# A change to a kernel

A Trainium2 kernel in raw Bass. Each change is traced through the code before it is run; then its result is given, and at the end why.

## The inputs

From the reference program:

~~~python
kernel_name = 'mk_adaln_d2_jaxref_r8_5e7a4c'
~~~

The reference program's inputs, by name, type and shape:

~~~text
L0_attn_x: float32 [8, 512, 128]
L0_attn_Wq: float32 [128, 1024]
L0_attn_Wk: float32 [128, 256]
L0_attn_Wv: float32 [128, 256]
L0_attn_Wo: float32 [1024, 128]
L0_ffn_w_gate: float32 [352, 128]
L0_ffn_w_up: float32 [352, 128]
L0_ffn_w_down: float32 [128, 352]
L0_c: float32 [8, 128]
L0_wmod: float32 [128, 768]
L1_attn_Wq: float32 [128, 128]
L1_attn_bq: float32 [128]
L1_attn_Wk: float32 [128, 128]
L1_attn_bk: float32 [128]
L1_attn_Wv: float32 [128, 128]
L1_attn_bv: float32 [128]
L1_attn_Wo: float32 [128, 128]
L1_attn_bo: float32 [128]
L1_attn_rel_bias_table: float32 [32, 16]
L1_attn_grep_W: float32 [8, 8]
L1_attn_grep_b: float32 [8]
L1_attn_grep_a: float32 [1, 16, 1, 1]
L1_ffn_w_gate: float32 [352, 128]
L1_ffn_w_up: float32 [352, 128]
L1_ffn_w_down: float32 [128, 352]
L1_c: float32 [8, 128]
L1_wmod: float32 [128, 768]
~~~

## The kernel

This version passes the check below. Parts that the changes do not touch are left out, as marked.

~~~python
from contextlib import ExitStack
import numpy as np
import concourse.bass as bass
from concourse import mybir
F32 = mybir.dt.float32
BF16 = mybir.dt.bfloat16
FP16 = mybir.dt.float16
I32 = mybir.dt.int32
ALU = mybir.AluOpType
ACT = mybir.ActivationFunctionType
X = mybir.AxisListType.X
B, L, D = 8, 512, 128
QT = L // 128
TILES = B * QT
H0, KV0, DH0 = 16, 4, 64
G0 = H0 // KV0
PAIRS = H0 // 2
LN_EPS = 1e-5
SHIFT = 1024.0
# ... lines 20 to 23 left out
        def tsb(name, shape, dt=F32):
            return ex.enter_context(nc.sbuf_tensor(f"{tag}_{name}", shape, dt))
        def psb(name, shape, dt=F32):
            return ex.enter_context(nc.psum_tensor(f"{tag}_{name}", shape, dt))
        def sem(name):
            return ex.enter_context(nc.semaphore(f"{tag}_{name}"))
# ... lines 30 to 39 left out
        loaded, exped, silu_ok, tr_ok, ct_ok = sem("loaded"), sem("exped"), sem("silu"), sem("tr"), sem("ct")
        mt_ok, bc_ok, bc_used, chain = sem("mt"), sem("bc"), sem("bcu"), sem("chain")
        block = ex.enter_context(nc.Block())
        @block.sync
        def _(sp):
            sp.dma_start(c_sb[:], c).then_inc(loaded, 16)
            sp.dma_start(w[:], wmod).then_inc(loaded, 16)
        @block.scalar
        def _(act):
            act.wait_ge(loaded, 32)
            nc.scalar.activation(e_sb[:], c_sb[:], ACT.Exp, scale=-1.0).then_inc(exped, 1)
            for b in range(B):
                act.wait_ge(bc_ok, b + 1)
                nc.scalar.activation(out_bc[:, b, :, :], pM[:, b % 2, :].rearrange("p (a d) -> p a d", d=D),
                                     ACT.Copy).then_inc(bc_used, 1)
        @block.tensor
        def _(pe):
            pe.wait_ge(silu_ok, 1)
            nc.tensor.transpose(pT[:, 0:B], s_sb[:], ident[0:B, 0:B]).then_inc(tr_ok, 1)
            pe.wait_ge(ct_ok, 2)
            for j in range(2):
                last = nc.tensor.matmul(pT[:, 64 + j * B:64 + (j + 1) * B], w[:, j * D:(j + 1) * D], cT[:],
                                        start=True, stop=True)
            last.then_inc(mt_ok, 1)
            for b in range(B):
                if b >= 2:
                    pe.wait_ge(bc_used, b - 1)
                nc.tensor.matmul(pM[:, b % 2, :], cB[:, b, :], w[:, 2 * D:6 * D],
                                 start=True, stop=True).then_inc(bc_ok, 1)
# ... lines 69 to 152 left out
    job, rope = {}, {}
# ... lines 154 to 164 left out
        def sb(name, shape, dt=F32):
            return ex.enter_context(nc.sbuf_tensor(f"a0_{name}", shape, dt))
        def psb(name, shape, dt=F32):
            return ex.enter_context(nc.psum_tensor(f"a0_{name}", shape, dt))
        def sem(name):
            return ex.enter_context(nc.semaphore(f"a0_{name}"))
# ... lines 171 to 176 left out
        wo = sb("wo", [128, PAIRS, D])
# ... lines 178 to 180 left out
        half = sb("half", [128, QT])
        eps = sb("eps", [128, QT])
        stats = sb("stats", [128, QT, 6])
        mv = sb("mv", [128, QT, 2])
        veps = sb("veps", [128, QT])
        rstd = sb("rstd", [128, QT])
        xhat = sb("xhat", [128, QT, D])
        hT = sb("hT", [D, L])
# ... lines 189 to 205 left out
        wq = probs[:, 0, 0, :, :].rearrange("p h l -> p (h l)")
        wk = probs[:, 0, 1, 0, 0:KV0 * DH0]
        wv = probs[:, 0, 1, 0, KV0 * DH0:2 * KV0 * DH0]
        p_lo = sb("p_lo", [128, 2, QT, 2, L], FP16)
        rsum = sb("rsum", [128, 2, QT])
        o_n = sb("o_n", [128, 2, QT, 128])
        oT = sb("oT", [128, PAIRS, L])
        yg = sb("yg", [128, QT, D])
        ps_s = psb("ps_s", [128, 2, 2, L])
        ps_o = psb("ps_o", [128, 2, 512])
        ps_m = psb("ps_m", [128, 2, 512])
        loaded, ready = sem("loaded"), sem("ready")
        swapped, w_hi_done = sem("swapped"), sem("whi")
        full = [sem("full0"), sem("full1")]
        free = [sem("free0"), sem("free1")]
        ln_stat, ln_agg, ln_eps, ln_rstd, ln_done = (sem(n) for n in ("lnst", "lnag", "lnep", "lnrs", "lnx"))
        ht_done, v_hi_done, v_done = sem("ht"), sem("vhi"), sem("vd")
# ... lines 223 to 230 left out
        block = ex.enter_context(nc.Block())
# ... lines 232 to 600 left out
INNER = 352
KB, NB = D // BLK, INNER // BLK
# ... lines 603 to 610 left out
    eng.tensor_reduce(amax, x, axis=X, op=ALU.max, apply_absolute_value=True)
# ... lines 612 to 618 left out
def ffn_weights(nc, ex, ident, dram, tag, w_gu, w_dn):
    with ExitStack() as e2:
# ... lines 621 to 623 left out
        sc = e2.enter_context(nc.sbuf_tensor(f"{tag}_sc", [128, 3, 6 * KB + NB], F32))
        pt = e2.enter_context(nc.psum_tensor(f"{tag}_pt", [128, 4, 512], F32))
        zeroed, loaded, quantized, turned = (e2.enter_context(nc.semaphore(f"{tag}_{n}"))
                                             for n in ("zeroed", "loaded", "quantized", "turned"))
        block = e2.enter_context(nc.Block())
        wf = w[:].rearrange("p n k -> p (n k)")
        @block.sync
        def _(sp):
            sp.wait_ge(zeroed, 1)
            for a, name in ((0, "w_gate"), (1, "w_up")):
                sp.dma_start(wf[:, 3 * a * D:(3 * a + 2) * D].rearrange("p (t k) -> p t k", k=D),
                             dram[name][0:256, :].rearrange("(t p) k -> p t k", p=128)).then_inc(loaded, 16)
                sp.dma_start(wf[0:96, (3 * a + 2) * D:(3 * a + 3) * D],
                             dram[name][256:INNER, :]).then_inc(loaded, 16)
            sp.dma_start(wf[:, 6 * D:], dram["w_down"]).then_inc(loaded, 16)
# ... lines 639 to 657 left out
        def _(pe):
            pe.wait_ge(quantized, 1)
            for a in range(2):
                for k, (k0, rows) in enumerate(K_TILES):
                    src = wf[0:rows, (3 * a + k) * D:(3 * a + k + 1) * D]
                    nc.tensor.transpose(pt[:, a, k0:k0 + rows], src, ident[0:rows, 0:rows])
            for k, (k0, rows) in enumerate(K_TILES):
                last = nc.tensor.transpose(pt[0:rows, 2, k * D:(k + 1) * D], wf[:, 6 * D + k0:6 * D + k0 + rows],
                                           ident[:])
            last.then_inc(turned, 1)
        @block.scalar
        def _(act):
            act.wait_ge(turned, 1)
            for a in range(2):
                nc.scalar.activation(w_gu[:, a * INNER:(a + 1) * INNER], pt[:, a, 0:INNER], ACT.Copy)
            for k, (k0, rows) in enumerate(K_TILES):
                nc.scalar.activation(w_dn[0:rows, k, :], pt[0:rows, 2, k * D:(k + 1) * D], ACT.Copy)
def ffn(nc, x_sb, mod_bc, ident, dram, tag):
    with ExitStack() as ex:
        def sb(name, shape, dt=F32):
            return ex.enter_context(nc.sbuf_tensor(f"{tag}_{name}", shape, dt))
        def psb(name, shape):
            return ex.enter_context(nc.psum_tensor(f"{tag}_{name}", shape, F32))
        def sem(name):
            return ex.enter_context(nc.semaphore(f"{tag}_{name}"))
# ... lines 683 to 685 left out
        stats = sb("stats", [128, QT, 6])
        mv = sb("mv", [128, QT, 2])
        veps = sb("veps", [128, QT])
        negm = sb("negm", [128, QT])
        rstd = sb("rstd", [128, QT])
        shift = sb("shift", [128, QT])
        consts = sb("consts", [128, 3, QT])
        xhat = sb("xhat", [128, QT, D])
# ... lines 694 to 699 left out
        sig = sb("sig", [128, 2, INNER])
# ... lines 701 to 706 left out
        yg = sb("yg", [128, QT, D])
        ps_h = psb("ps_h", [D, QT * 128])
        ps_gu = psb("ps_gu", [128, 2, 2, 512])
        ps_t = psb("ps_t", [128, 2, 512])
        ps_y = psb("ps_y", [128, QT, D])
# ... lines 712 to 715 left out
        block = ex.enter_context(nc.Block())
        def has(g):
            return 0 <= g < B
        STEPS = range(-2, B + 1)
        @block.tensor
        def _(pe):
# ... lines 722 to 731 left out
            def turn(g, half):
# ... lines 733 to 735 left out
                for t in range(2):
                    n0 = (2 * half + t) * INNER
                    for k, (k0, rows) in enumerate(K_TILES):
                        dst = ps_t[0:rows, k // 2, (k % 2) * 256 + t * 128:(k % 2) * 256 + (t + 1) * 128]
# ... lines 740 to 769 left out
        def _(act):
# ... lines 771 to 773 left out
            for i in STEPS:
# ... lines 775 to 795 left out
                if has(i + 2):
                    act.wait_ge(rstd_ok, i + 3)
                    x = x_sb[:, QT * (i + 2):QT * (i + 3), :]
                    for t in range(QT):
                        nc.scalar.activation(xhat[:, t, :], x[:, t, :], ACT.Identity, bias=shift[:, t:t + 1],
                                             scale=rstd[:, t:t + 1]).then_inc(xhat_ok, 1)
        @block.vector
        def _(dve):
# ... lines 804 to 819 left out
            def negated_round(r, c):
                flat = "p n k -> p (n k)"
# ... lines 822 to 826 left out
            for i in STEPS:
                if has(i):
                    hidden(i, 0)
                if has(i + 1):
# ... lines 831 to 835 left out
                    nc.vector.drain()
# ... lines 837 to 844 left out
                if has(i):
                    nc.vector.drain()
# ... lines 847 to 849 left out
                if has(i + 2):
# ... lines 851 to 853 left out
                    nc.vector.drain()
                    for t in range(QT):
                        last = nc.vector.bn_aggr(mv[:, t, :], stats[:, t, :])
                    last.then_inc(agg, 1)
                if has(i - 1):
                    g = i - 1
                    x = x_sb[:, QT * g:QT * (g + 1), :]
                    dve.wait_ge(y_full, 2 * g + 2)
                    nc.vector.tensor_tensor(yg[:], ps_y[:], mod_bc[:, g:g + 1, 3, :].to_broadcast([128, QT, D]),
                                            ALU.mult).then_inc(y_read, 1)
                    nc.vector.drain()
                    nc.vector.tensor_tensor(x, x, yg[:], ALU.add)
                if has(i):
                    dve.wait_ge(c2_ok, i + 1)
                    negated_round(r2, c2).then_inc(n2_ok, 1)
        @block.gpsimd
        def _(pool):
            nc.gpsimd.memset(consts[:, 0, :], -0.5)
            nc.gpsimd.memset(consts[:, 1, :], LN_EPS)
            nc.gpsimd.memset(consts[:, 2, :], 0.0)
            nc.gpsimd.drain()
            for i in STEPS:
                if has(i - 1):
                    g = i - 1
                    pool.wait_ge(n2_ok, g + 1)
                    if g >= 1:
                        pool.wait_ge(t_full, 2 * g)
                    nc.gpsimd.tensor_tensor(q2[:], r2[:], s2[:, 1, :].unsqueeze(2).to_broadcast([128, QT * NB, BLK]),
                                            ALU.mult).then_inc(q2_ok, 1)
                if has(i + 1):
                    g = i + 1
                    pool.wait_ge(n1_ok, g + 1)
                    if g >= 1:
                        pool.wait_ge(hT_full, g)
                    nc.gpsimd.tensor_tensor(q1[:], r1[:], s1[:, 1, :].unsqueeze(2).to_broadcast([128, QT * KB, BLK]),
                                            ALU.mult).then_inc(q1_ok, 1)
                if has(i + 2):
                    g = i + 2
                    pool.wait_ge(agg, g + 1)
                    nc.gpsimd.tensor_tensor(veps[:], mv[:, :, 1], consts[:, 1, :], ALU.add)
                    nc.gpsimd.tensor_tensor(negm[:], consts[:, 2, :], mv[:, :, 0], ALU.subtract)
                    nc.gpsimd.drain()
                    if g >= 1:
                        pool.wait_ge(xhat_ok, QT * g)
                    nc.gpsimd.tensor_tensor(rstd[:], veps[:], consts[:, 0, :], ALU.pow)
                    nc.gpsimd.drain()
                    nc.gpsimd.tensor_tensor(shift[:], negm[:], rstd[:], ALU.mult).then_inc(rstd_ok, 1)
H1, DH1 = 16, 8
# ... lines 902 to 1170 stand in the diff
            return ex.enter_context(nc.sbuf_tensor(name, shape, dt))
        x_sb = sb("x_sb", [128, TILES, D])
        ident = sb("ident", [128, 128])
        modT = sb("modT", [D, 2, B])
        mod_bc = sb("mod_bc", [128, B, 4, D])
        with ExitStack() as e2:
            x_in = e2.enter_context(nc.semaphore("x_in"))
            block = e2.enter_context(nc.Block())
            @block.sync
            def _(sp):
                sp.dma_start(ident[:], t["ident"]).then_inc(x_in, 16)
                sp.dma_start(x_sb[:], t["x"].rearrange("b (t p) d -> p (b t) d", p=128)).then_inc(x_in, 16)
                sp.wait_ge(x_in, 32)
        modulation(nc, ex, sb, t["c0"], t["wmod0"], modT, mod_bc, ident, "m0")
        layer0_attention(nc, x_sb, modT, mod_bc, ident, dict(
            wq=t["wq0"], wk=t["wk0"], wv=t["wv0"], wo=t["wo0"], cos=t["cos"], sin=t["sin"]))
        ffn(nc, x_sb, mod_bc, ident, dict(w_gate=t["wg0"], w_up=t["wu0"], w_down=t["wd0"]), "f0")
        modulation(nc, ex, sb, t["c1"], t["wmod1"], modT, mod_bc, ident, "m1")
        layer1_attention(nc, x_sb, modT, mod_bc, ident, dict(
            wq=t["wq1"], wk=t["wk1"], wv=t["wv1"], wo=t["wo1"], bq=t["bq1"], bk=t["bk1"], bv=t["bv1"], bo=t["bo1"],
            table=t["table"], gw=t["gw"], gb=t["gb"], ga=t["ga"], mask=t["mask"]))
        ffn(nc, x_sb, mod_bc, ident, dict(w_gate=t["wg1"], w_up=t["wu1"], w_down=t["wd1"]), "f1")
        with ExitStack() as e2:
            stored = e2.enter_context(nc.semaphore("stored"))
            block = e2.enter_context(nc.Block())
            @block.sync
            def _(sp):
                sp.dma_start(out.rearrange("b (t p) d -> p (b t) d", p=128), x_sb[:]).then_inc(stored, 16)
                sp.wait_ge(stored, 16)
NAMES = {
    "x": "L0_attn_x", "wq0": "L0_attn_Wq", "wk0": "L0_attn_Wk", "wv0": "L0_attn_Wv", "wo0": "L0_attn_Wo",
    "c0": "L0_c", "wmod0": "L0_wmod", "wg0": "L0_ffn_w_gate", "wu0": "L0_ffn_w_up", "wd0": "L0_ffn_w_down",
    "wq1": "L1_attn_Wq", "wk1": "L1_attn_Wk", "wv1": "L1_attn_Wv", "wo1": "L1_attn_Wo",
    "bq1": "L1_attn_bq", "bk1": "L1_attn_bk", "bv1": "L1_attn_bv", "bo1": "L1_attn_bo",
    "table": "L1_attn_rel_bias_table", "gw": "L1_attn_grep_W", "gb": "L1_attn_grep_b", "ga": "L1_attn_grep_a",
# ... lines 1206 to 1217 left out
def kernel(**inputs):
# ... lines 1219 to 1222 left out
    arrays["gw"] = np.ascontiguousarray(np.tile(arrays["gw"].T, (H1, 1)))
# ... lines 1224 to 1230 left out
~~~

## The check

Each version is built for the chip and then run in the instruction-level simulator with its race detector on. The run must end, and the outputs must be finite and agree with the reference within bounds. A version can fail by a data race, a semaphore race, a deadlock, NaN or inf, wrong values, a read of memory that it has not written, or a refusal by the build. The simulator fills memory that was never written with NaN and refuses most reads of bytes that still belong to an earlier tile. The race detector takes semaphore waits and drains, with what follows from them, as order. Queue order serves between TensorE's matmuls and transposes, except in the row-tile case below; on another engine it does not order a compute instruction's write after an earlier compute instruction's read, whatever the distance. It also counts as data races, when nothing orders them, two engines on one PSUM bank and 32-partition quadrant, reads included; two matmuls from different row tiles of one tiling mode into one bank and quadrant; and two Pool instructions in which different Q7 cores both read or both write the same 16 partitions, the cores being counted from each operand's start partition. A wait on an engine's compute instruction covers its earlier compute instructions. Most reads of SBUF or PSUM bytes last written under another tensor's name are refused, padding included.

## Change 1, to the kernel above

~~~diff
--- before.py
+++ after.py
@@ -902,269 +902,432 @@
 NBUCK = 32
 NG = 2 * H1
 NW = 3 * D + NG
+HB = B // 2
+def layer1_weights(nc, ex, mod_bc, ident, dram, tag, w_all, b_hl, wo_g, bo_hl, bias, grep_a):
+    with ExitStack() as e2:
+        def tsb(name, shape, dt=F32):
+            return e2.enter_context(nc.sbuf_tensor(f"{tag}_{name}", shape, dt))
+        w = tsb("w", [D, 4, D])
+        gw = tsb("gw", [D, 8])
+        gws = tsb("gws", [D, 2])
+        gm = tsb("gm", [D, NG])
+        mask = tsb("mask", [D, H1])
+        bq = tsb("bq", [D, 1])
+        gb = tsb("gb", [1, 8])
+        gbs = tsb("gbs", [1, 2])
+        bo = tsb("bo", [1, D])
+        b_all = tsb("b_all", [1, NW])
+        b_lo = tsb("b_lo", [1, NW], FP16)
+        bo_g = tsb("bo_g", [1, B * D])
+        bo_lo = tsb("bo_lo", [1, B * D], FP16)
+        table = tsb("table", [128, NBUCK, H1])
+        pt = e2.enter_context(nc.psum_tensor(f"{tag}_pt", [D, 512], F32))
+        pg = e2.enter_context(nc.psum_tensor(f"{tag}_pg", [D, 512], F32))
+        loaded, masked, turned, biased, b_hi_ok, lo_ok, moved = (
+            e2.enter_context(nc.semaphore(f"{tag}_{n}"))
+            for n in ("loaded", "masked", "turned", "biased", "bhi", "lo", "moved"))
+        block = e2.enter_context(nc.Block())
+        LOADS = 14
+        scale = DH1 ** -0.5
+        @block.sync
+        def _(sp):
+            loads = [(w[:, k, :], dram[n]) for k, n in enumerate(("wq", "wk", "wv", "wo"))]
+            loads += [(mask[:], dram["mask"]), (bq[:], dram["bq"].rearrange("(p o) -> p o", o=1)),
+                      (gb[:], dram["gb"].rearrange("(o n) -> o n", o=1)),
+                      (table[:].rearrange("p n h -> p (n h)"),
+                       dram["table"].rearrange("(o n) h -> o (n h)", o=1).to_broadcast([128, NBUCK * H1])),
+                      (grep_a[:], dram["ga"].rearrange("a h b c -> a (h b c)").to_broadcast([128, H1])),
+                      (bo[:], dram["bo"].rearrange("(o n) -> o n", o=1))]
+            loads += [(b_all[:, k * D:(k + 1) * D], dram[n].rearrange("(o n) -> o n", o=1))
+                      for k, n in enumerate(("bq", "bk", "bv"))]
+            loads += [(gw[:], dram["gw"])]
+            assert len(loads) == LOADS
+            for dst, src in loads:
+                sp.dma_start(dst, src).then_inc(loaded, 16)
+            sp.wait_ge(lo_ok, 1)
+            sp.dma_start(b_hl[1:2, :], b_lo[:]).then_inc(moved, 16)
+            sp.dma_start(bo_hl[1:2, :], bo_lo[:]).then_inc(moved, 16)
+            sp.wait_ge(moved, 32)
+        @block.gpsimd
+        def _(pool):
+            pool.wait_ge(loaded, LOADS * 16)
+            flat = bias[:].rearrange("p t s h -> p (t s) h")
+            for rel in range(1 - B, B):
+                row = -rel if rel <= 0 else NBUCK // 2 + rel
+                n = B - abs(rel)
+                first = rel if rel >= 0 else -rel * B
+                nc.gpsimd.tensor_copy(flat[:, first:first + (n - 1) * (B + 1) + 1:B + 1, :],
+                                      table[:, row:row + 1, :].to_broadcast([128, n, H1]))
+        @block.vector
+        def _(dve):
+            dve.wait_ge(loaded, LOADS * 16)
+            nc.vector.tensor_reduce(gws[:], gw[:].rearrange("p (c j) -> p c j", c=2), axis=X, op=ALU.add)
+            nc.vector.tensor_reduce(gbs[:], gb[:].rearrange("p (c j) -> p c j", c=2), axis=X, op=ALU.add)
+            nc.vector.drain()
+            for c in range(2):
+                last = nc.vector.tensor_scalar(gm[:, c * H1:(c + 1) * H1], mask[:], gws[:, c:c + 1], None, ALU.mult)
+            last.then_inc(masked, 1)
+            nc.vector.tensor_tensor(bo_g[:].rearrange("o (b d) -> o b d", d=D), mod_bc[0:1, :, 0, :],
+                                    bo[:].unsqueeze(1).to_broadcast([1, B, D]), ALU.mult)
+            dve.wait_ge(turned, 1)
+            nc.vector.tensor_tensor(b_all[:, 3 * D:NW].rearrange("o (c h) -> o c h", c=2),
+                                    pg[0:1, 64:64 + NG].rearrange("o (c h) -> o c h", c=2),
+                                    gbs[:].unsqueeze(2).to_broadcast([1, 2, H1]), ALU.add)
+            nc.vector.tensor_scalar(b_all[:, 0:D], b_all[:, 0:D], scale, None, ALU.mult)
+            nc.vector.drain()
+            nc.vector.tensor_copy(b_hl[0:1, :], b_all[:])
+            nc.vector.tensor_copy(bo_hl[0:1, :], bo_g[:])
+            nc.vector.drain()
+            nc.vector.tensor_tensor(b_lo[:], b_all[:], b_hl[0:1, :], ALU.subtract)
+            nc.vector.tensor_tensor(bo_lo[:], bo_g[:], bo_hl[0:1, :], ALU.subtract).then_inc(lo_ok, 1)
+            nc.vector.tensor_copy(w_all[:, 3 * D:NW], pg[:, 0:NG])
+            nc.vector.tensor_tensor(wo_g[:], pg[:, 2 * D:3 * D].unsqueeze(1).to_broadcast([D, B, D]),
+                                    mod_bc[:, :, 0, :], ALU.mult)
+        @block.scalar
+        def _(act):
+            act.wait_ge(turned, 1)
+            nc.scalar.activation(w_all[:, 0:D], pt[:, 0:D], ACT.Copy, scale=scale)
+            nc.scalar.activation(w_all[:, D:3 * D], pt[:, D:3 * D], ACT.Copy)
+        @block.tensor
+        def _(pe):
+            pe.wait_ge(masked, 1)
+            for k in range(3):
+                nc.tensor.transpose(pt[:, k * D:(k + 1) * D], w[:, k, :], ident[:])
+            nc.tensor.transpose(pg[:, 2 * D:3 * D], w[:, 3, :], ident[:])
+            nc.tensor.matmul(pg[:, 0:NG], w[:, 0, :], gm[:], start=True, stop=True)
+            nc.tensor.matmul(pg[0:1, 64:64 + NG], bq[:], gm[:], start=True, stop=True).then_inc(turned, 1)
 def layer1_attention(nc, x_sb, modT, mod_bc, ident, dram):
     tag = "a1"
     with ExitStack() as ex:
         def sb(name, shape, dt=F32):
             return ex.enter_context(nc.sbuf_tensor(f"{tag}_{name}", shape, dt))
+        def psb(name, shape):
+            return ex.enter_context(nc.psum_tensor(f"{tag}_{name}", shape, F32))
         def sem(name):
             return ex.enter_context(nc.semaphore(f"{tag}_{name}"))
         w_all = sb("w_all", [D, NW])
-        b_all = sb("b_all", [1, NW])
-        wo = sb("wo", [D, D])
-        bo = sb("bo", [1, D])
-        ones = sb("ones", [1, 128])
+        b_hl = sb("b_hl", [2, NW], FP16)
+        wo_g = sb("wo_g", [D, B, D])
+        bo_hl = sb("bo_hl", [2, B * D], FP16)
+        ones = sb("ones", [2, 128], FP16)
         bias = sb("bias", [128, B, B, H1])
         grep_a = sb("grep_a", [128, H1])
-        with ExitStack() as e2:
-            def tsb(name, shape):
-                return e2.enter_context(nc.sbuf_tensor(f"{tag}_{name}", shape, F32))
-            w = tsb("w", [D, 4, D])
-            gw = tsb("gw", [D, 8])
-            gws = tsb("gws", [D, 2])
-            gm = tsb("gm", [D, NG])
-            mask = tsb("mask", [D, H1])
-            bq = tsb("bq", [D, 1])
-            gb = tsb("gb", [1, 8])
-            gbs = tsb("gbs", [1, 2])
-            table = tsb("table", [128, NBUCK, H1])
-            pt = e2.enter_context(nc.psum_tensor(f"{tag}_pt", [D, 512], F32))
-            pg = e2.enter_context(nc.psum_tensor(f"{tag}_pg", [D, 512], F32))
-            loaded, masked, turned, done = (e2.enter_context(nc.semaphore(f"{tag}_{n}"))
-                                            for n in ("loaded", "masked", "turned", "done"))
-            block = e2.enter_context(nc.Block())
-            LOADS = 14
-            @block.sync
-            def _(sp):
-                loads = [(w[:, k, :], dram[n]) for k, n in enumerate(("wq", "wk", "wv", "wo"))]
-                loads += [(mask[:], dram["mask"]), (bq[:], dram["bq"].rearrange("(p o) -> p o", o=1)),
-                          (gb[:], dram["gb"].rearrange("(o n) -> o n", o=1)),
-                          (table[:].rearrange("p n h -> p (n h)"),
-                           dram["table"].rearrange("(o n) h -> o (n h)", o=1).to_broadcast([128, NBUCK * H1])),
-                          (grep_a[:], dram["ga"].rearrange("a h b c -> a (h b c)").to_broadcast([128, H1])),
-                          (bo[:], dram["bo"].rearrange("(o n) -> o n", o=1))]
-                loads += [(b_all[:, k * D:(k + 1) * D], dram[n].rearrange("(o n) -> o n", o=1))
-                          for k, n in enumerate(("bq", "bk", "bv"))]
-                loads += [(gw[:], dram["gw"])]
-                assert len(loads) == LOADS
-                for dst, src in loads:
-                    sp.dma_start(dst, src).then_inc(loaded, 16)
-            @block.vector
-            def _(dve):
-                nc.vector.memset(ones[:], 1.0)
-                dve.wait_ge(loaded, LOADS * 16)
-                nc.vector.tensor_reduce(gws[:], gw[:].rearrange("p (c j) -> p c j", c=2), axis=X, op=ALU.add)
-                nc.vector.tensor_reduce(gbs[:], gb[:].rearrange("p (c j) -> p c j", c=2), axis=X, op=ALU.add)
-                nc.vector.drain()
-                for c in range(2):
-                    last = nc.vector.tensor_scalar(gm[:, c * H1:(c + 1) * H1], mask[:], gws[:, c:c + 1], None, ALU.mult)
-                last.then_inc(masked, 1)
-                flat = bias[:].rearrange("p t s h -> p (t s) h")
-                for rel in range(1 - B, B):
-                    row = -rel if rel <= 0 else NBUCK // 2 + rel
-                    n = B - abs(rel)
-                    first = rel if rel >= 0 else -rel * B
-                    nc.vector.tensor_copy(flat[:, first:first + (n - 1) * (B + 1) + 1:B + 1, :],
-                                          table[:, row:row + 1, :].to_broadcast([128, n, H1]))
-                dve.wait_ge(turned, 1)
-                nc.vector.tensor_copy(w_all[:, 0:3 * D], pt[:, 0:3 * D])
-                nc.vector.tensor_copy(wo[:], pt[:, 3 * D:4 * D])
-                nc.vector.tensor_copy(w_all[:, 3 * D:NW], pg[:, 0:NG])
-                nc.vector.tensor_tensor(b_all[:, 3 * D:NW].rearrange("o (c h) -> o c h", c=2),
-                                        pg[0:1, 64:64 + NG].rearrange("o (c h) -> o c h", c=2),
-                                        gbs[:].unsqueeze(2).to_broadcast([1, 2, H1]), ALU.add)
-            @block.tensor
-            def _(pe):
-                pe.wait_ge(masked, 1)
-                for k in range(4):
-                    nc.tensor.transpose(pt[:, k * D:(k + 1) * D], w[:, k, :], ident[:])
-                nc.tensor.matmul(pg[:, 0:NG], w[:, 0, :], gm[:], start=True, stop=True)
-                nc.tensor.matmul(pg[0:1, 64:64 + NG], bq[:], gm[:], start=True, stop=True).then_inc(turned, 1)
-        stats = sb("stats", [128, B, 6])
-        mv = sb("mv", [128, B, 2])
+        layer1_weights(nc, ex, mod_bc, ident, dram, tag, w_all, b_hl, wo_g, bo_hl, bias, grep_a)
+        stats = sb("stats", [128, 2, B, 6])
+        mv = sb("mv", [128, 2, B, 2])
         veps = sb("veps", [128, B])
-        rstd = sb("rstd", [128, B])
-        consts = sb("consts", [128, 2, B])
+        negm = sb("negm", [128, B])
+        rstd = sb("rstd", [128, 2, B])
+        shift = sb("shift", [128, 2, B])
+        consts = sb("consts", [128, 3, B])
         xhat = sb("xhat", [128, B, D])
         hT = sb("hT", [D, B, 128])
-        qkvg = sb("qkvg", [128, B, NW])
-        eg = sb("eg", [128, B, 2, H1])
+        qkvg = sb("qkvg", [128, 2, B, NW])
+        sig = sb("sig", [128, 2, B, 2, H1])
         gate = sb("gate", [128, B, H1])
         gbias = sb("gbias", [128, B, B, H1])
-        N_PROD = 4
-        prod = sb("prod", [128, N_PROD, B, D])
+        s_prod = sb("s_prod", [128, B, B, D])
+        p_prod = sb("p_prod", [128, B, B, D])
         score = sb("score", [128, B, B, H1])
         mx = sb("mx", [128, B, H1])
-        prob = sb("prob", [128, B, B, H1])
+        prob = sb("prob", [128, HB, B, H1])
         den = sb("den", [128, B, H1])
+        rden = sb("rden", [128, B, H1])
         o_n = sb("o_n", [128, B, D])
         oT = sb("oT", [D, B, 128])
-        yg = sb("yg", [128, B, D])
-        ps_h = ex.enter_context(nc.psum_tensor(f"{tag}_ps_h", [D, B, 128], F32))
-        ps_q = ex.enter_context(nc.psum_tensor(f"{tag}_ps_q", [128, 2, 512], F32))
-        ps_o = ex.enter_context(nc.psum_tensor(f"{tag}_ps_o", [128, B, D], F32))
-        ps_y = ex.enter_context(nc.psum_tensor(f"{tag}_ps_y", [128, B, D], F32))
-        (agg, rstd_ok, xhat_ok, h_full, h_read, q_full, q_read, eg_ok, s_mul_pool, s_mul_dve, s_sum, score_ok, prob_ok,
-         p_mul_pool, p_mul_dve, p_sum, on_ok, o_full, o_read, y_full, qkv_used) = (
-            sem(n) for n in "agg rstd xhat hf hr qf qr eg smp smd ss sc pr pmp pmd ps on of or yf qu".split())
+        ps_q = psb("ps_q", [128, HB, D])
+        ps_p = psb("ps_p", [128, HB, B, H1])
+        ps_o = psb("ps_o", [128, B, D])
+        ps_r = psb("ps_r", [128, 2, 512])
+        ready, agg, rstd_ok, xhat_ok, ht_ok, q_ok, kvg_ok, sig_ok, gate_ok, gbias_ok = (
+            sem(n) for n in ("ready", "agg", "rstd", "xhat", "ht", "q", "kvg", "sig", "gate", "gbias"))
+        s_mul_pool, s_mul_dve, s_sum, score_ok, prob_ok = (sem(n) for n in ("smp", "smd", "ssum", "score", "prob"))
+        p_mul_pool, p_mul_dve, p_sum, on_ok, ot_ok, x_ok = (sem(n) for n in ("pmp", "pmd", "psum", "on", "ot", "xok"))
+        full = [sem("full0"), sem("full1")]
+        free = [sem("free0"), sem("free1")]
         block = ex.enter_context(nc.Block())
-        ON_POOL = [1, 3, 6]
-        NP_, ND_ = len(ON_POOL), B - len(ON_POOL)
-        def before(t, mine):
-            return sum(u < t for u in mine)
-        ON_DVE = [t for t in range(B) if t not in ON_POOL]
-        def x_tiles(i):
-            return x_sb[:].rearrange("p (b q) d -> p b q d", q=QT)[:, :, bass.ds(i, 1), :].rearrange(
-                "p b q d -> p b (q d)")
-        def score_product(eng, t):
-            return eng.tensor_tensor(prod[:, t % N_PROD, :, :], qkvg[:, t:t + 1, 0:D].to_broadcast([128, B, D]),
-                                     qkvg[:, :, D:2 * D], ALU.mult)
-        def value_product(eng, t):
-            return eng.tensor_tensor(prod[:, t % N_PROD, :, :].rearrange("p s (h d) -> p s h d", d=DH1),
-                                     prob[:, t, :, :].unsqueeze(3).to_broadcast([128, B, H1, DH1]),
-                                     qkvg[:, :, 2 * D:3 * D].rearrange("p s (h d) -> p s h d", d=DH1), ALU.mult)
+        def has(r):
+            return 0 <= r < QT
+        job = {}
+        def number(*key):
+            job[key] = len(job)
+        for r in range(-1, QT + 1):
+            if has(r + 1):
+                for half in range(2):
+                    number("HT", r + 1, half)
+                for b in range(HB):
+                    number("KVG", r + 1, b)
+            if has(r - 1):
+                for half in range(2):
+                    number("OT", r - 1, half)
+            if has(r + 1):
+                for b in range(HB, B):
+                    number("KVG", r + 1, b)
+            if has(r - 1):
+                for half in range(2):
+                    number("Y", r - 1, half)
+        def bank_of(*key):
+            return ps_r[:, job[key] % 2, :]
+        def wait_full(eng, *key):
+            n = job[key]
+            eng.wait_ge(full[n % 2], n // 2 + 1)
+        def wait_free(eng, *key):
+            n = job[key]
+            if n >= 2:
+                eng.wait_ge(free[n % 2], n // 2)
+        def columns(b):
+            return slice(D, NW) if b < HB else slice(0, NW)
+        def x_tiles(r, b0=0, b1=B):
+            return x_sb[:].rearrange("p (b q) d -> p b q d", q=QT)[:, b0:b1, r, :]
         @block.tensor
         def _(pe):
-            with pe.Fori(0, QT) as i:
-                def after(s, n, per):
-                    pe.wait_ge(s, i * per + n)
-                after(xhat_ok, 1, 1)
-                for b in range(B):
-                    last = nc.tensor.transpose(ps_h[:, b, :], xhat[:, b, :], ident[:])
-                last.then_inc(h_full, 1)
-                for b in range(B):
-                    after(h_read, b + 1, B)
-                    if b >= 2:
-                        after(q_read, b - 1, B)
-                    nc.tensor.matmul(ps_q[:, b % 2, 0:NW], hT[:, b, :], w_all[:], start=True, stop=False)
-                    nc.tensor.matmul(ps_q[:, b % 2, 0:NW], ones[:], b_all[:], start=False, stop=True).then_inc(q_full, 1)
-                for t in range(B):
-                    mine, s = (ON_POOL, p_mul_pool) if t in ON_POOL else (ON_DVE, p_mul_dve)
-                    after(s, before(t, mine) + 1, len(mine))
-                    for k in range(B):
-                        last = nc.tensor.matmul(ps_o[:, t, :], ident[:], prod[:, t % N_PROD, k, :],
-                                                start=(k == 0), stop=(k == B - 1))
-                    last.then_inc(p_sum, 1)
-                after(on_ok, 1, 1)
-                for t in range(B):
-                    last = nc.tensor.transpose(ps_y[:, t, :], o_n[:, t, :], ident[:])
-                last.then_inc(o_full, 1)
-                after(o_read, 1, 1)
-                for t in range(B):
-                    nc.tensor.matmul(ps_y[:, t, :], oT[:, t, :], wo[:], start=True, stop=False)
-                    last = nc.tensor.matmul(ps_y[:, t, :], ones[:], bo[:], start=False, stop=True)
-                last.then_inc(y_full, 1)
+            pe.wait_ge(ready, 1)
+            def turn_in(r):
+                pe.wait_ge(xhat_ok, B * (r + 1))
+                for half in range(2):
+                    wait_free(pe, "HT", r, half)
+                    for k in range(HB):
+                        last = nc.tensor.transpose(bank_of("HT", r, half)[:, k * 128:(k + 1) * 128],
+                                                   xhat[:, half * HB + k, :], ident[:])
+                    last.then_inc(full[job["HT", r, half] % 2], 1)
+            def project(r, b):
+                wait_free(pe, "KVG", r, b)
+                pe.wait_ge(ht_ok, B * r + b + 1)
+                cols = columns(b)
+                out = bank_of("KVG", r, b)[:, 0:cols.stop - cols.start]
+                nc.tensor.matmul(out, hT[:, b, :], w_all[:, cols], start=True, stop=False)
+                nc.tensor.matmul(out, ones[:], b_hl[:, cols], start=False,
+                                 stop=True).then_inc(full[job["KVG", r, b] % 2], 1)
+            for r in range(-1, QT + 1):
+                if has(r + 1):
+                    turn_in(r + 1)
+                    for b in range(HB):
+                        project(r + 1, b)
+                if has(r - 1):
+                    pe.wait_ge(on_ok, r)
+                    for half in range(2):
+                        wait_free(pe, "OT", r - 1, half)
+                        for k in range(HB):
+                            last = nc.tensor.transpose(bank_of("OT", r - 1, half)[:, k * 128:(k + 1) * 128],
+                                                       o_n[:, half * HB + k, :], ident[:])
+                        last.then_inc(full[job["OT", r - 1, half] % 2], 1)
+                if has(r + 1):
+                    for b in range(HB, B):
+                        project(r + 1, b)
+                if has(r - 1):
+                    for half in range(2):
+                        wait_free(pe, "Y", r - 1, half)
+                        bank = bank_of("Y", r - 1, half)
+                        pe.wait_ge(ot_ok, 2 * (r - 1) + half + 1)
+                        nc.tensor.matmul(bank, ones[:], bo_hl[:, half * HB * D:(half + 1) * HB * D],
+                                         start=True, stop=False)
+                        for k in range(HB):
+                            last = nc.tensor.matmul(bank[:, k * D:(k + 1) * D], oT[:, half * HB + k, :],
+                                                    wo_g[:, half * HB + k, :], start=False, stop=(k == HB - 1))
+                        last.then_inc(full[job["Y", r - 1, half] % 2], 1)
+                if has(r + 1):
+                    if r >= 0:
+                        pe.wait_ge(s_mul_dve, HB * (r + 1))
+                    nc.tensor.matmul(ps_q[:].rearrange("p b d -> p (b d)"), ones[:],
+                                     b_hl[:, 0:D].unsqueeze(1).to_broadcast([2, HB, D]), start=True, stop=False)
+                    for b in range(HB):
+                        last = nc.tensor.matmul(ps_q[:, b, :], hT[:, b, :], w_all[:, 0:D], start=False,
+                                                stop=(b == HB - 1))
+                    last.then_inc(q_ok, 1)
+                if has(r):
+                    if r >= 1:
+                        pe.wait_ge(on_ok, r)
+                    for k in range(HB):
+                        for t, s in ((k, p_mul_dve), (HB + k, p_mul_pool)):
+                            pe.wait_ge(s, HB * r + k + 1)
+                            for j in range(B):
+                                last = nc.tensor.matmul(ps_o[:, t, :], ident[:], p_prod[:, t, j, :],
+                                                        start=(j == 0), stop=(j == B - 1))
+                            last.then_inc(p_sum, 1)
         @block.scalar
         def _(act):
-            with act.Fori(0, QT) as i:
-                def after(s, n, per):
-                    act.wait_ge(s, i * per + n)
-                after(h_full, 1, 1)
+            def normalise(r):
+                act.wait_ge(rstd_ok, r + 1)
+                if r >= 1:
+                    wait_full(act, "HT", r - 1, 1)
                 for b in range(B):
-                    nc.scalar.activation(hT[:, b, :], ps_h[:, b, :], ACT.Identity, bias=modT[:, 0, b:b + 1],
-                                         scale=modT[:, 1, b:b + 1]).then_inc(h_read, 1)
-                for b in range(B):
-                    after(q_full, b + 1, B)
-                    nc.scalar.activation(qkvg[:, b, :], ps_q[:, b % 2, 0:NW], ACT.Copy).then_inc(q_read, 1)
-                after(q_read, B, B)
-                nc.scalar.activation(eg[:].rearrange("p b c h -> p b (c h)"), qkvg[:, :, 3 * D:NW], ACT.Exp,
-                                     scale=-1.0).then_inc(eg_ok, 1)
-                after(score_ok, 1, 1)
-                nc.scalar.activation(prob[:], score[:], ACT.Exp).then_inc(prob_ok, 1)
-                after(o_full, 1, 1)
-                nc.scalar.activation(oT[:], ps_y[:], ACT.Copy).then_inc(o_read, 1)
+                    nc.scalar.activation(xhat[:, b, :], x_sb[:, QT * b + r, :], ACT.Identity,
+                                         bias=shift[:, r % 2, b:b + 1], scale=rstd[:, r % 2, b:b + 1]
+                                         ).then_inc(xhat_ok, 1)
+            def modulate(r):
+                if r >= 1:
+                    act.wait_ge(q_ok, r)
+                for half in range(2):
+                    wait_full(act, "HT", r, half)
+                    for k in range(HB):
+                        b = half * HB + k
+                        last = nc.scalar.activation(hT[:, b, :], bank_of("HT", r, half)[:, k * 128:(k + 1) * 128],
+                                                    ACT.Identity, bias=modT[:, 0, b:b + 1],
+                                                    scale=modT[:, 1, b:b + 1]).then_inc(ht_ok, 1)
+                    last = nc.scalar.drain()
+                    last.then_inc(free[job["HT", r, half] % 2], 1)
+            def keep(r, b):
+                wait_full(act, "KVG", r, b)
+                if b == 0 and r >= 2:
+                    act.wait_ge(p_mul_pool, HB * (r - 1))
+                    act.wait_ge(p_mul_dve, HB * (r - 1))
+                cols = columns(b)
+                nc.scalar.activation(qkvg[:, r % 2, b, cols], bank_of("KVG", r, b)[:, 0:cols.stop - cols.start],
+                                     ACT.Copy).then_inc(free[job["KVG", r, b] % 2], 1)
+            for r in range(-1, QT + 1):
+                if has(r + 1):
+                    normalise(r + 1)
+                    modulate(r + 1)
+                    for b in range(HB):
+                        keep(r + 1, b)
+                if has(r - 1):
+                    if r >= 2:
+                        wait_full(act, "Y", r - 2, 1)
+                    for half in range(2):
+                        wait_full(act, "OT", r - 1, half)
+                        nc.scalar.activation(oT[:, half * HB:(half + 1) * HB, :].rearrange("p b n -> p (b n)"),
+                                             bank_of("OT", r - 1, half), ACT.Copy).then_inc(ot_ok, 1)
+                if has(r + 1):
+                    for b in range(HB, B):
+                        keep(r + 1, b)
+                    nc.scalar.drain().then_inc(kvg_ok, 1)
+                    if r >= 1:
+                        act.wait_ge(gate_ok, r)
+                    nc.scalar.activation(sig[:, (r + 1) % 2, :, :, :].rearrange("p b c h -> p b (c h)"),
+                                         qkvg[:, (r + 1) % 2, :, 3 * D:NW], ACT.Sigmoid).then_inc(sig_ok, 1)
+                if has(r):
+                    act.wait_ge(score_ok, r + 1)
+                    if r >= 1:
+                        act.wait_ge(p_mul_dve, HB * r)
+                        act.wait_ge(p_mul_pool, HB * r)
+                    nc.scalar.activation(ps_p[:], score[:, 0:HB, :, :], ACT.Exp).then_inc(prob_ok, 1)
+                    nc.scalar.activation(prob[:], score[:, HB:B, :, :], ACT.Exp).then_inc(prob_ok, 1)
         @block.gpsimd
         def _(pool):
             nc.gpsimd.memset(consts[:, 0, :], -0.5)
             nc.gpsimd.memset(consts[:, 1, :], LN_EPS)
+            nc.gpsimd.memset(consts[:, 2, :], 0.0)
             nc.gpsimd.drain()
-            with pool.Fori(0, QT) as i:
-                def after(s, n, per):
-                    pool.wait_ge(s, i * per + n)
-                after(agg, 1, 1)
-                nc.gpsimd.tensor_tensor(veps[:], mv[:, :, 1], consts[:, 1, :], ALU.add)
+            def spread(r):
+                pool.wait_ge(agg, r + 1)
+                nc.gpsimd.tensor_tensor(veps[:], mv[:, r % 2, :, 1], consts[:, 1, :], ALU.add)
+                nc.gpsimd.tensor_tensor(negm[:], consts[:, 2, :], mv[:, r % 2, :, 0], ALU.subtract)
                 nc.gpsimd.drain()
-                nc.gpsimd.tensor_tensor(rstd[:], veps[:], consts[:, 0, :], ALU.pow).then_inc(rstd_ok, 1)
-                after(q_read, B, B)
-                for t in ON_POOL:
-                    if t >= N_PROD:
-                        after(s_sum, t - N_PROD + 1, B)
-                    score_product(nc.gpsimd, t).then_inc(s_mul_pool, 1)
-                after(prob_ok, 1, 1)
-                for t in ON_POOL:
-                    if t >= N_PROD:
-                        after(p_sum, t - N_PROD + 1, B)
-                    value_product(nc.gpsimd, t).then_inc(p_mul_pool, 1)
+                if r >= 2:
+                    pool.wait_ge(xhat_ok, B * (r - 1))
+                nc.gpsimd.tensor_tensor(rstd[:, r % 2, :], veps[:], consts[:, 0, :], ALU.pow)
+                nc.gpsimd.drain()
+                nc.gpsimd.tensor_tensor(shift[:, r % 2, :], negm[:], rstd[:, r % 2, :], ALU.mult).then_inc(rstd_ok, 1)
+                nc.gpsimd.drain()
+            spread(0)
+            spread(1)
+            for r in range(QT):
+                pool.wait_ge(kvg_ok, r + 1)
+                if r >= 1:
+                    pool.wait_ge(s_sum, B * r)
+                for t in range(HB, B):
+                    nc.gpsimd.tensor_tensor(s_prod[:, t, :, :],
+                                            qkvg[:, r % 2, t:t + 1, 0:D].to_broadcast([128, B, D]),
+                                            qkvg[:, r % 2, :, D:2 * D], ALU.mult).then_inc(s_mul_pool, 1)
+                pool.wait_ge(gate_ok, r + 1)
+                nc.gpsimd.tensor_tensor(gbias[:], gate[:].unsqueeze(2).to_broadcast([128, B, B, H1]), bias[:],
+                                        ALU.mult).then_inc(gbias_ok, 1)
+                if has(r + 2):
+                    spread(r + 2)
+                pool.wait_ge(prob_ok, 2 * (r + 1))
+                for t in range(HB, B):
+                    if r >= 1:
+                        pool.wait_ge(p_sum, B * r)
+                    nc.gpsimd.tensor_tensor(p_prod[:, t, :, :].rearrange("p s (h d) -> p s h d", d=DH1),
+                                            prob[:, t - HB, :, :].unsqueeze(3).to_broadcast([128, B, H1, DH1]),
+                                            qkvg[:, r % 2, :, 2 * D:3 * D].rearrange("p s (h d) -> p s h d", d=DH1),
+                                            ALU.mult).then_inc(p_mul_pool, 1)
         @block.vector
         def _(dve):
-            with dve.Fori(0, QT) as i:
-                def after(s, n, per):
-                    dve.wait_ge(s, i * per + n)
-                x = x_tiles(i)
+            nc.vector.memset(ones[:], 1.0).then_inc(ready, 1)
+            def statistics(r):
+                if r >= 2:
+                    dve.wait_ge(rstd_ok, r - 1)
                 for b in range(B):
-                    nc.vector.bn_stats(stats[:, b, :], x[:, b, :])
+                    nc.vector.bn_stats(stats[:, r % 2, b, :], x_sb[:, QT * b + r, :])
                 nc.vector.drain()
                 for b in range(B):
-                    last = nc.vector.bn_aggr(mv[:, b, :], stats[:, b, :])
+                    last = nc.vector.bn_aggr(mv[:, r % 2, b, :], stats[:, r % 2, b, :])
                 last.then_inc(agg, 1)
-                after(rstd_ok, 1, 1)
-                for b in range(B):
-                    last = nc.vector.tensor_scalar(xhat[:, b, :], x[:, b, :], mv[:, b, 0:1], rstd[:, b:b + 1],
-                                                   ALU.subtract, ALU.mult)
-                last.then_inc(xhat_ok, 1)
-                after(eg_ok, 1, 1)
-                nc.vector.tensor_scalar(eg[:], eg[:], 1.0, None, ALU.add)
+            def score_sum(t, per, n):
+                s, value = (s_mul_dve, per * HB + t + 1) if t < HB else (s_mul_pool, per * HB + t - HB + 1)
+                dve.wait_ge(s, value)
+                nc.vector.tensor_reduce(score[:, t, :, :].rearrange("p s h -> p (s h)"),
+                                        s_prod[:, t, :, :].rearrange("p s (h d) -> p (s h) d", d=DH1),
+                                        axis=X, op=ALU.add).then_inc(s_sum, 1)
+            def normalise_out(r):
+                dve.wait_ge(p_sum, B * (r + 1))
+                if r >= 1:
+                    wait_full(dve, "OT", r - 1, 1)
+                nc.vector.tensor_tensor(o_n[:].rearrange("p t (h d) -> p t h d", d=DH1),
+                                        ps_o[:].rearrange("p t (h d) -> p t h d", d=DH1),
+                                        rden[:].unsqueeze(3).to_broadcast([128, B, H1, DH1]),
+                                        ALU.mult).then_inc(on_ok, 1)
+            def residual(r):
+                for half in range(2):
+                    wait_full(dve, "Y", r, half)
+                    x = x_tiles(r, half * HB, (half + 1) * HB)
+                    nc.vector.tensor_tensor(x, bank_of("Y", r, half).rearrange("p (b d) -> p b d", d=D), x,
+                                            ALU.add).then_inc(free[job["Y", r, half] % 2], 1)
+            statistics(0)
+            statistics(1)
+            for r in range(QT):
+                dve.wait_ge(sig_ok, r + 1)
+                if r >= 1:
+                    dve.wait_ge(gbias_ok, r)
+                nc.vector.tensor_tensor(gate[:], sig[:, r % 2, :, 1, :],
+                                        grep_a[:].unsqueeze(1).to_broadcast([128, B, H1]), ALU.mult)
                 nc.vector.drain()
-                nc.vector.reciprocal(eg[:], eg[:])
-                nc.vector.drain()
-                nc.vector.tensor_tensor(gate[:], eg[:, :, 1, :], grep_a[:].unsqueeze(1).to_broadcast([128, B, H1]),
-                                        ALU.mult)
-                nc.vector.drain()
-                nc.vector.scalar_tensor_tensor(out=gate[:], in0=gate[:], scalar=-1.0, in1=eg[:, :, 0, :],
+                nc.vector.scalar_tensor_tensor(out=gate[:], in0=gate[:], scalar=-1.0, in1=sig[:, r % 2, :, 0, :],
                                                op0=ALU.add, op1=ALU.mult)
                 nc.vector.drain()
-                nc.vector.tensor_scalar(gate[:], gate[:], 2.0, None, ALU.add)
-                nc.vector.drain()
-                nc.vector.tensor_tensor(gbias[:], gate[:].unsqueeze(2).to_broadcast([128, B, B, H1]), bias[:], ALU.mult)
-                for t in range(B + 1):
-                    if t < B and t in ON_DVE:
-                        if t >= N_PROD:
-                            after(s_sum, t - N_PROD + 1, B)
-                        score_product(nc.vector, t).then_inc(s_mul_dve, 1)
-                    if t >= 1:
-                        u = t - 1
-                        mine, s = (ON_POOL, s_mul_pool) if u in ON_POOL else (ON_DVE, s_mul_dve)
-                        after(s, before(u, mine) + 1, len(mine))
-                        nc.vector.tensor_reduce(score[:, u, :, :].rearrange("p s h -> p (s h)"),
-                                                prod[:, u % N_PROD, :, :].rearrange("p s (h d) -> p (s h) d", d=DH1),
-                                                axis=X, op=ALU.add).then_inc(s_sum, 1)
-                after(s_sum, B, B)
+                nc.vector.tensor_scalar(gate[:], gate[:], 2.0, None, ALU.add).then_inc(gate_ok, 1)
+                dve.wait_ge(kvg_ok, r + 1)
+                dve.wait_ge(q_ok, r + 1)
+                for k in range(HB):
+                    nc.vector.tensor_tensor(s_prod[:, k, :, :], ps_q[:, k:k + 1, :].to_broadcast([128, B, D]),
+                                            qkvg[:, r % 2, :, D:2 * D], ALU.mult).then_inc(s_mul_dve, 1)
+                    if k >= 1:
+                        score_sum(k - 1, r, k)
+                    if k == 2 and has(r - 1):
+                        normalise_out(r - 1)
+                score_sum(HB - 1, r, 0)
+                for k in range(HB):
+                    score_sum(HB + k, r, 0)
+                if has(r - 1):
+                    residual(r - 1)
+                dve.wait_ge(gbias_ok, r + 1)
+                dve.wait_ge(s_sum, B * (r + 1))
                 flat = "p t s h -> p (t s h)"
-                nc.vector.scalar_tensor_tensor(out=score[:].rearrange(flat), in0=score[:].rearrange(flat),
-                                               scalar=DH1 ** -0.5, in1=gbias[:].rearrange(flat),
-                                               op0=ALU.mult, op1=ALU.add)
+                nc.vector.tensor_tensor(score[:].rearrange(flat), score[:].rearrange(flat), gbias[:].rearrange(flat),
+                                        ALU.add)
                 nc.vector.drain()
                 nc.vector.tensor_reduce(mx[:], score[:].rearrange("p t s h -> p t h s"), axis=X, op=ALU.max)
                 nc.vector.drain()
                 nc.vector.tensor_tensor(score[:], score[:], mx[:].unsqueeze(2).to_broadcast([128, B, B, H1]),
                                         ALU.subtract).then_inc(score_ok, 1)
-                after(prob_ok, 1, 1)
-                nc.vector.tensor_reduce(den[:], prob[:].rearrange("p t s h -> p t h s"), axis=X, op=ALU.add)
-                for t in ON_DVE:
-                    if t >= N_PROD:
-                        after(p_sum, t - N_PROD + 1, B)
-                    value_product(nc.vector, t).then_inc(p_mul_dve, 1)
-                nc.vector.reciprocal(den[:], den[:])
+                if has(r + 2):
+                    statistics(r + 2)
+                dve.wait_ge(prob_ok, 2 * (r + 1))
+                for k in range(HB):
+                    if r >= 1:
+                        dve.wait_ge(p_sum, B * (r - 1) + 2 * k + 1)
+                    nc.vector.tensor_tensor(p_prod[:, k, :, :].rearrange("p s (h d) -> p s h d", d=DH1),
+                                            ps_p[:, k, :, :].unsqueeze(3).to_broadcast([128, B, H1, DH1]),
+                                            qkvg[:, r % 2, :, 2 * D:3 * D].rearrange("p s (h d) -> p s h d", d=DH1),
+                                            ALU.mult).then_inc(p_mul_dve, 1)
+                nc.vector.tensor_reduce(den[:, 0:HB, :], ps_p[:].rearrange("p t s h -> p t h s"), axis=X, op=ALU.add)
+                nc.vector.tensor_reduce(den[:, HB:B, :], prob[:].rearrange("p t s h -> p t h s"), axis=X, op=ALU.add)
                 nc.vector.drain()
-                after(p_sum, B, B)
-                nc.vector.tensor_tensor(o_n[:].rearrange("p t (h d) -> p t h d", d=DH1),
-                                        ps_o[:].rearrange("p t (h d) -> p t h d", d=DH1),
-                                        den[:].unsqueeze(3).to_broadcast([128, B, H1, DH1]), ALU.mult).then_inc(on_ok, 1)
-                after(y_full, 1, 1)
-                nc.vector.tensor_tensor(yg[:], ps_y[:], mod_bc[:, :, 0, :], ALU.mult)
-                nc.vector.drain()
-                nc.vector.tensor_tensor(x, x, yg[:], ALU.add)
-                nc.vector.drain()
+                nc.vector.reciprocal(rden[:], den[:])
+                nc.vector.drain().then_inc(x_ok, 1)
+            normalise_out(QT - 1)
+            residual(QT - 1)
 def program(nc, t, out):
     with ExitStack() as ex:
         def sb(name, shape, dt=F32):
~~~

### Trace

1. Hunks in order.
- New `layer1_weights`: temporaries, `pt` and `pg` (one bank each), semaphores `loaded`, `masked`, `turned`, `lo`, `moved`. The bias table fill moves to Pool. Scale 1/sqrt(8) is folded into q weights and bias. Biases are split into FP16 hi/lo rows. The mod gate is folded into `wo_g` and `bo_g`.
- Buffers: `qkvg`, `sig`, `stats`, `mv`, `rstd`, `shift` get two slots; `s_prod` and `p_prod` get eight; `prob` halves, with the other half in PSUM as `ps_p`.
- PSUM becomes `ps_q`, `ps_p`, `ps_o`, `ps_r`.
- The `Fori` loops become Python loops. A `job` table numbers the users of `ps_r`'s two banks, guarded by `full[0..1]` and `free[0..1]`.
- The PE, ACT, Pool and DVE bodies are rewritten around that table.

2. Space. PSUM: `ps_q` 4·128·4 = 2048 B, `ps_p` 4·8·16·4 = 2048 B, `ps_o` 2 banks, `ps_r` 2 banks, so 6 of 8. SBUF: the visible large tensors (`x_sb` 16 KiB, `mod_bc` 16 KiB, `qkvg` 26 KiB, two products 64 KiB, the rest about 45 KiB) come to about 167 KiB, well under 208.

3. Weights block. Is row 1 of `b_hl` written before PE reads it? SP waits `lo_ok` 1, moves both rows, and waits `moved` 32, the sum of two 16s. `lo_ok` sits on the `bo_lo` instruction, which also covers `b_lo`. The DVE chain `b_all` -> `b_hl` -> `b_lo` has a drain at each hop. ACT reads only `pt` and DVE only `pg`, so no bank is shared. The gate weights use the unscaled `w[:, 0, :]` and `bq`, as they must, while q is scaled in both weight and bias. This block closes.

4. Accumulation. In Y, `start=True` covers all 512 columns with the bias, then four `start=False` matmuls add onto set bits. `ps_q` has the same form. The Trainium skill states that such matmuls add where the bit is set, so both are sound. In `ps_o`, each group of eight finishes before the next `start` in its bank, so nothing is lost.

5. Job numbers by hand.
- r=-1: HT0 = 0,1; KVG0 = 2..9.
- r=0: HT1 = 10,11; KVG1 = 12..19.
- r=1: HT2 = 20,21; KVG2 b0..3 = 22..25; OT0 = 26,27; KVG2 b4..7 = 28..31; Y0 = 32,33.
- r=2: HT3 = 34,35, and so on up to Y3 = 54,55.
PE issues in this same order.

6. First trip. PE waits `ready` 1, then `xhat_ok` 8. ACT gets there through `agg` 1 and `rstd_ok` 1. Jobs 0 and 1 need no free. Job 2 needs `free[0]` >= 1, given by the drain in `modulate` for half 0. Job 3 needs `free[1]` >= 1, given by half 1. Each KVG is freed by `.then_inc(free[job["KVG", r, b] % 2], 1)`. The last, job 9, needs `free[1]` >= 4: jobs 1, 3, 5, 7 supply it. PE then fills `ps_q` and `q_ok` becomes 1.

7. r=0. `normalise(1)` overwrites `xhat` after `wait_full` of HT 0,1. `modulate(1)` waits `q_ok` 1, so `hT` is no longer read. DVE forms four products from `ps_q`, and PE refills it only after `s_mul_dve` 4. Could ACT overwrite `ps_p` while DVE's `den` reduction still reads it? `p_mul_dve` does not cover that read, but ACT also waits `score_ok` r+1, which DVE raises after the previous trip's reduction. Closed. `prob_ok` reaches 2, the products run, and `p_sum` reaches 8.

8. r=1 up to OT. `statistics(2)` follows `score_ok` 1 on DVE, so `agg` 3, `rstd_ok` 3 and `xhat_ok` 24 arrive. HT2 and KVG2 b0..3 (jobs 20..25) pass, and `keep(2, 0)` has `p_mul_pool` 4 and `p_mul_dve` 4. PE waits `on_ok` 1. DVE reaches `normalise_out(0)` at k=2, having `sig_ok` 2, `kvg_ok` 2 and `q_ok` 2 from r=0. Job 26 needs `free[0]` >= 13: even jobs 0..24 are thirteen. Job 27 needs `free[1]` >= 13: odd jobs 1..25 are thirteen. Both run.

9. Who frees OT's banks? ACT's reader is `nc.scalar.activation(oT[:, half * HB:...], bank_of("OT", r - 1, half), ACT.Copy).then_inc(ot_ok, 1)`. It raises only `ot_ok`. The complete list of `free` increments in the attention block is the drain in `modulate` (HT), `keep` (KVG) and `residual` (Y). None is keyed "OT".

10. Next on PE: `project(2, 4)`, job 28, calls `wait_free`, which is `eng.wait_ge(free[0], 14)`. The increments so far are even jobs 0..24, thirteen in all. Job 26 gave none. A further increment of `free[0]` could come only from even jobs 28 and up (KVG2 b4, b6, Y0, ...), and all of these need PE past this wait. The value stays at 13.

11. Could an extra increment elsewhere make up the count? `modulate`'s drain is once per half, `keep` once per KVG, `residual` once per half. `residual(0)` waits `wait_full` of Y0 (job 32), which lies behind the stuck PE. Nothing compensates. ACT then waits in `keep(2, 4)` for `full[0]` 15; DVE waits in `residual(0)`; Pool waits for `prob_ok` 4, which ACT has not reached. All four stop.

12. Remaining places, briefly. `oT` reuse waits Y's full, Pool's operands are all in SBUF, and each DVE `tensor_tensor` takes at most one PSUM tensor. The bias matmul gives a 3-D broadcast `rhs` to a 2-D output of equal size, 512. The Trainium skill does not say how the builder matches these, and no printed line refuses it.

13. Weighing. No race, unwritten read or illegal operand shows on the way to trip r=1. The missing `free` for the OT jobs stops PE at job 28 on every schedule, with 13 against the needed 14. The forecast is a deadlock.

Verdict before the run: it deadlocks (chance of passing: 3 in 100).

### Result

The version deadlocked.

~~~text
DeadlockException: Deadlock detected!
simulate(): machine quiescent with 13 timeline(s) still parked — deadlock:
  Core 0: PE waits for ACT, ACT waits for PE.
  The program has branches, so an instruction said to be still to come may never run.
  Core 0: PE is stuck at I-11768 (EventSemaphore, just before kernel.py:1098): a1_free0 (Sem215) is 13 and must be >= 14. ACT I-12269 (Activation, kernel.py:1175) would add 1, but ACT is stuck at it; 10 more instructions would add to it.
  Core 0: ACT is stuck at I-12269 (Activation, kernel.py:1175): a1_full0 (Sem213) is 14 and must be >= 15. PE I-11770 (Matmult, kernel.py:1099) would add 1, but comes 2 instructions a
~~~

## Trying a fix

Steps 9 and 10 found this fault. The message agrees: PE holds at `a1_free0` 13 against 14 for job 28, while ACT holds at `a1_full0` 14 against 15, in `keep(2, 4)`. Both OT readers must return their bank, once per half.

~~~diff
--- before.py
+++ after.py
@@ -1188,4 +1188,5 @@
                         nc.scalar.activation(oT[:, half * HB:(half + 1) * HB, :].rearrange("p b n -> p (b n)"),
                                              bank_of("OT", r - 1, half), ACT.Copy).then_inc(ot_ok, 1)
+                        nc.scalar.drain().then_inc(free[job["OT", r - 1, half] % 2], 1)
                 if has(r + 1):
                     for b in range(HB, B):
~~~

The drain after each OT copy orders the bank's read before its `free` increment, the form `modulate` already uses. Job 28 then sees 14 and job 29 sees 14; at the end job 54 needs 27, supplied by even jobs 0 to 52. Each later increment follows the counted ones through `full`, so the mixed ACT and DVE increments do not race. The remaining risk is a race or a value error in trips 1 to 3, which the deadlock hid. Chance of passing: 87 in 100.

The patched version passed the check.

The run confirms that one `free` increment per OT job lets all trips finish without a race or wrong values; the patched version was not run on a chip. The patch cures the fault and leaves `ot_ok` as the signal that `oT` is written. With the drain after each copy, the next ACT instruction starts only once that copy has ended.

## Why change 1 failed

The rule comes from the code. `wait_free` makes job n wait for `free[n % 2]` to reach `n // 2`, so each earlier job of that parity has to give exactly one increment. Before the change PE turned the output into `ps_y`, and ACT's `o_read`, which PE awaited before it wrote `ps_y` again, announced both that `oT` was written and that the two banks of `ps_y` were free.

A chip would hang too: no instruction that can still run raises the semaphore, and the Trainium skill's page on debugging hangs names unsatisfiable semaphore waits as a cause.

The trace in hindsight. The forecast was right, by the real cause. Steps 9 and 10 decided it.

Step 11 is false in "Pool waits for `prob_ok` 4". At r=1 Pool first calls `spread(3)`, which needs `agg` >= 4. `agg` is 3, because `statistics(3)` stands after `residual(0)` on the stuck DVE. Pool parks at `agg`, and the deadlock is unchanged.

The open doubt of step 12, the 3-D broadcast `rhs` on a 2-D output, is settled for builder and simulator: the patched version keeps it and passes. No chip run shows it.

To carry over. When several kinds of job share rotating banks and waits are computed from a job number, check that every job of every kind gives exactly one increment of its bank's shared `free` semaphore once the bank has been read. A private semaphore such as `ot_ok` may be raised as well, but does not count.
